# A change to a kernel

A Trainium2 kernel in Tile. Each change is traced through the code before it is run; then its result is given, and at the end why.

## The inputs

From the reference program:

~~~python
kernel_name = 'mk_conv_preact_d4_conv_nchw128_c5f77c'
~~~

The reference program's inputs, by name, type and shape:

~~~text
x: float32 [8, 128, 56, 56]
L0_conv_W_qkv: float32 [128, 384]
L0_conv_b_qkv: float32 [384]
L0_conv_lepe_w: float32 [128, 1, 3, 3]
L0_conv_lepe_b: float32 [128]
L0_conv_W_o: float32 [128, 128]
L0_conv_b_o: float32 [128]
L1_conv_gamma: float32 [128]
L1_conv_beta: float32 [128]
L1_conv_w_in: float32 [256, 128]
L1_conv_b_in: float32 [256]
L1_conv_w_ih: float32 [512, 256]
L1_conv_b_ih: float32 [512]
L1_conv_w_hh: float32 [512, 512]
L1_conv_b_hh: float32 [512]
L1_conv_w_out: float32 [128, 512]
L1_conv_b_out: float32 [128]
L2_conv_w3: float32 [128, 128, 3, 3]
L2_conv_w1: float32 [128, 128]
L2_conv_b: float32 [128, 128]
L3_conv_w1: float32 [128, 128, 3, 3]
L3_conv_w2: float32 [128, 128, 3, 3]
L3_conv_gamma1: float32 [128]
L3_conv_beta1: float32 [128]
L3_conv_mean1: float32 [128]
L3_conv_var1: float32 [128]
L3_conv_gamma2: float32 [128]
L3_conv_beta2: float32 [128]
L3_conv_mean2: float32 [128]
L3_conv_var2: float32 [128]
~~~

## The kernel

This version passes the check below. Parts that the changes do not touch are left out, as marked.

~~~python
import itertools
from contextlib import ExitStack
import ml_dtypes
import numpy as np
import concourse.bass as bass
import concourse.tile as tile
from concourse import mybir
from concourse._compat import with_exitstack
F32 = mybir.dt.float32
I32 = mybir.dt.int32
BF16 = mybir.dt.bfloat16
U32 = mybir.dt.uint32
# ... lines 13 to 15 left out
PSUM = bass.MemoryType.PSUM
P = 128
B = 8
HW = 56
NPX = HW * HW
NW = 7
WS = 8
NWIN = NW * NW
WPX = WS * WS
BLK = NW * WPX
NBLK = NPX // BLK
TOPK = 4
QSCALE = 128.0 ** -0.5
RIN, RH = 256, 512
KI, KH = RIN // P, RH // P
PW = HW + 2
EPS = 1e-5
NCH = 17
TC = 186
LEAD = NCH * TC - NPX
WARM = 56
CL = P // 4
# ... lines 38 to 40 left out
def conv_stack_kernel(ctx: ExitStack, tc: tile.TileContext, a: dict, out: bass.AP):
    nc = tc.nc
    const = ctx.enter_context(tc.tile_pool(name="const", bufs=1))
    xpool = ctx.enter_context(tc.tile_pool(name="x", bufs=1))
    small = ctx.enter_context(tc.tile_pool(name="small", bufs=2))
    dram = ctx.enter_context(tc.tile_pool(name="dram", bufs=1, space=bass.MemoryType.DRAM))
    X = xpool.tile([P, B, NPX], F32, name="X")
    xkeep = dram.tile([B, P, NPX], F32, name="xkeep")
    def load_const(name, shape, pool=None):
        t = (pool or const).tile(shape, F32, name=f"c_{name}", tag=f"c_{name}")
        nc.scalar.dma_start(t, a[name])
        return t
    def load_x(b, lo, hi, engine):
        cols = slice(lo * BLK, hi * BLK)
        engine.dma_start(X[:, b, cols], a["x"][b][:, cols])
    for lo, hi in ((0, 2), (2, 4), (4, 6), (6, 7)):
# ... lines 57 to 63 stand in the diff
    nc.vector.memset(eps, EPS)
    def inv_std(var, n, name):
        sd = small.tile([P, n], F32, name=f"sd_{name}", tag=f"sd{n}")
        nc.scalar.activation(sd, var, AF.Sqrt, bias=eps)
        r = small.tile([P, n], F32, name=f"r_{name}", tag=f"r{n}")
        nc.vector.reciprocal(r, sd)
        return sd, r
    def channel_stats(b, mv, name):
        st = small.tile([P, NBLK, 6], F32, name=f"st_{name}", tag="st")
        for i in range(NBLK):
            nc.vector.bn_stats(st[:, i, :], X[:, b, i * BLK : (i + 1) * BLK])
        nc.vector.bn_aggr(mv, st.rearrange("p i s -> p (i s)"))
    def group_stats(mean, var, n, psum, tag, name):
        pm = psum.tile([P, n], F32, name=f"pm_{name}", tag=tag)
        nc.tensor.matmul(pm, gavg, mean, start=True, stop=True)
        gm = small.tile([P, n], F32, name=f"gm_{name}", tag=f"gm{n}")
        nc.vector.tensor_copy(gm, pm)
        d = small.tile([P, n], F32, name=f"d_{name}", tag=f"d{n}")
        nc.vector.tensor_sub(d, mean, gm)
        e = small.tile([P, n], F32, name=f"e_{name}", tag=f"e{n}")
        nc.vector.tensor_mul(e, d, d)
        nc.vector.tensor_add(e, e, var)
        pv = psum.tile([P, n], F32, name=f"pv_{name}", tag=tag)
        nc.tensor.matmul(pv, gavg, e, start=True, stop=True)
        return gm, d, pv
    def group_norm(b, psum, tag, name, mv=None):
        if mv is None:
            mv = small.tile([P, 2], F32, name=f"mv_{name}", tag="mv")
            channel_stats(b, mv, name)
        gm, _, pv = group_stats(mv[:, 0:1], mv[:, 1:2], 1, psum, tag, name)
        _, r = inv_std(pv, 1, name)
        return gm, r
    keep = ctx.enter_context(tc.tile_pool(name="keep", bufs=1))
    broken = keep.tile([1, 1], I32, name="broken")
    bg = keep.tile([P, KH], F32, name="bg")
    held = keep.tile([P, KH * (NCH - 1) * B // 16], F32, name="held")
    between = ExitStack()
    samp = between.enter_context(tc.tile_pool(name="samp", bufs=2))
    with ExitStack() as l0:
        c0 = l0.enter_context(tc.tile_pool(name="c0", bufs=1))
        strip = l0.enter_context(tc.tile_pool(name="strip", bufs=2))
        win = l0.enter_context(tc.tile_pool(name="win", bufs=2))
        ps_s = l0.enter_context(tc.tile_pool(name="ps_s", bufs=1, space=PSUM))
        ps_t = l0.enter_context(tc.tile_pool(name="ps_t", bufs=1, space=PSUM))
        def load(name, shape, src, engine, dtype=F32):
# ... lines 109 to 115 left out
        for lo, hi in ((0, 4), (4, 7)):
# ... lines 117 to 127 left out
        RING = 6
        ring = c0.tile([P, 4 * RING + 1, P], F32, name="ring", tag="ring")
# ... lines 130 to 145 left out
        qs, ks, selrs, v3s, lepes, os_, st1, norms = {}, {}, {}, {}, {}, {}, {}, {}
# ... lines 147 to 151 left out
        def psum(shape, name, dtype=F32):
            pool, tag = begun[-1] if begun else next(banks)
            return pool.tile(shape, dtype, name=name, tag=tag)
        def store(wait, engine, dst, src):
# ... lines 156 to 159 left out
        def measure(b):
            st = norms[b] = {}
            mv = small.tile([P, 2], F32, name=f"mv0_{b}", tag="mv0", bufs=3)
            stt = small.tile([P, NBLK, 6], F32, name=f"st0_{b}", tag="st0", bufs=3)
            def stats(i):
                nc.vector.bn_stats(stt[:, i, :], X[:, b, i * BLK : (i + 1) * BLK])
                if i == NBLK - 1:
                    nc.vector.bn_aggr(mv, stt.rearrange("p i s -> p (i s)"))
            def mean_mm():
                st["pm"] = psum([P, 1], f"pm0_{b}")
                nc.tensor.matmul(st["pm"], gavg, mv[:, 0:1], start=True, stop=True)
            def mean_end():
                st["gm"] = small.tile([P, 1], F32, name=f"gm0_{b}", tag="gm0", bufs=4)
                nc.vector.tensor_copy(st["gm"], st["pm"])
                d = small.tile([P, 1], F32, name=f"d0_{b}", tag="d0")
                nc.vector.tensor_sub(d, mv[:, 0:1], st["gm"])
                st["e"] = small.tile([P, 1], F32, name=f"e0_{b}", tag="e0")
                nc.vector.tensor_mul(st["e"], d, d)
                nc.vector.tensor_add(st["e"], st["e"], mv[:, 1:2])
            def var_mm():
                st["pv"] = psum([P, 1], f"pv0_{b}")
                nc.tensor.matmul(st["pv"], gavg, st["e"], start=True, stop=True)
            def first_root():
                sd = small.tile([P, 1], F32, name="sd0", tag="sd1")
# ... lines 184 to 191 left out
                nc.vector.tensor_scalar(v, st["pv"], EPS, None, ALU.add)
# ... lines 193 to 201 left out
        def preparation(b):
            st = norms.pop(b)
            xm = samp.tile([P, NWIN], F32, name=f"xm_{b}", tag="xm", bufs=1)
            first = samp.tile([P, NWIN, WPX], F32, name="vp_first", tag="kT") if b == 0 else None
            kT = samp.tile([P, NWIN, WPX], F32, name=f"kT_{b}", tag="kT")
            ks[b] = kT
            def normalise(i, scalar=False):
                dst = xw[:, i * NW : (i + 1) * NW, :].rearrange("p j (u v) -> p j u v", v=WS)
                src = X[:, b, i * BLK : (i + 1) * BLK].rearrange("p (u j v) -> p j u v", u=WS, v=WS)
# ... lines 211 to 213 left out
                    nc.vector.tensor_scalar(dst, src, st["gm"], st["r"], ALU.subtract, ALU.mult)
# ... lines 215 to 217 left out
            def normal(i):
                normalise(i)
                sums(i)
# ... lines 221 to 351 left out
                nc.vector.scalar_tensor_tensor(X[:, b, cols], st["py"], bo, X[:, b, cols], ALU.add, ALU.add)
# ... lines 353 to 361 left out
        ET = mybir.EngineType
        known = {}
        landed = [tc.alloc_semaphore(f"landed{k}") for k in range(RING)]
# ... lines 365 to 395 left out
        def fetch(p, last=None):
            for W, t in itertools.product((2 * p, 2 * p + 1), range(TOPK)):
# ... lines 398 to 408 left out
                dma.then_inc(landed[W % RING], 16)
                tc.no_tile_sem_insts.add(dma.ins.name)
# ... lines 411 to 463 left out
        def values(p):
            s_ = pairs[p]
            flat = ring.rearrange("p s c -> p (s c)")
            for W in (2 * p, 2 * p + 1):
                nc.tensor.wait_ge(landed[W % RING], 16 * (TOPK - W % 2) * (W // RING + 1))
            po = s_["po"] = psum([P, 2, 2, WPX], f"po_{p}")
            for o in range(2):
                for h in range(2):
                    for c in range(2):
                        for g in range(4):
# ... lines 474 to 478 left out
                            tc.declare_no_dep(mm.ins, group=f"rows{2 * p + o}", reason="waits on landed")
# ... lines 480 to 482 left out
            t = s_["turned"] = win.tile([P, 2, 4, CL], F32, name=f"turned_{p}", tag="turned", bufs=1)
# ... lines 484 to 516 left out
        def job(ready, due, get, scalar=False, size=ONE, name=None, behind=()):
# ... lines 518 to 523 left out
        order.enter_context(tc.manual_schedule(engines={ET.PE, ET.Activation, ET.DVE, ET.Pool}))
        def warm(n, cols):
            t = psum([P, cols], "warm")
            zeros = vrow[0].rearrange("p u v -> p (u v)")
            for _ in range(n):
                nc.tensor.matmul(t, zeros[:, :P], zeros[:, :cols], start=True, stop=True)
# ... lines 530 to 532 left out
        stats, mean, var = made[measure, 0] = measure(0)
# ... lines 534 to 540 left out
        _, keys, image, pixels, means, route, normalise, sums = made[preparation, 0] = preparation(0)
# ... lines 542 to 630 left out
        for lo, hi, n, f in sorted(loose, key=lambda t: t[0]):
# ... lines 632 to 652 left out
        at = 2 + KI
# ... lines 654 to 670 left out
        def rest():
# ... lines 672 to 715 left out
    def warm(n, psum, tag):
        t = psum.tile([P, P], F32, name="warm", tag=tag)
        for _ in range(n):
            nc.tensor.matmul(t, gavg, gavg, start=True, stop=True)
    with ExitStack() as l1:
        c1 = l1.enter_context(tc.tile_pool(name="c1", bufs=1))
        pre = ExitStack()
        ps_1 = pre.enter_context(tc.tile_pool(name="ps_1", bufs=1, space=PSUM))
        whh, wih, win_t, wout = weights
        at = np.cumsum([0] + [n for _, n in VECTORS])
        gamma, beta, bin_, bih, bhh, bout = (vecs[:, lo:hi] for lo, hi in zip(at, at[1:]))
        borders = pre.enter_context(ExitStack())
        borders.enter_context(tc.manual_schedule(engines={mybir.EngineType.PE}))
# ... lines 729 to 735 left out
        gm, d, pv = group_stats(mean, var, B, ps_1, "pa", "l1")
        warm(14, ps_1, "pa")
        sd, r = inv_std(pv, B, "l1")
# ... lines 739 to 755 left out
        nc.scalar.activation(root, sdb, AF.Tanh)
        nc.vector.tensor_mul(rb, rb, gamma)
        scl = keep.tile([P, B], F32, name="scl")
        nc.vector.tensor_scalar(scl, r, rb, None, ALU.mult)
        pre.close()
        fast = ExitStack()
        row = fast.enter_context(tc.tile_pool(name="row", bufs=2))
        ps_r = fast.enter_context(tc.tile_pool(name="ps_r", bufs=1, space=PSUM))
        ps_a = fast.enter_context(tc.tile_pool(name="ps_a", bufs=1, space=PSUM))
        NC = NCH * B
        blocks = wih.rearrange("p k (f i c) -> p k i f c", i=2, c=P)
        mixed = c1.tile([P, 4, KH // 2, P], F32, name="mixed")
        nc.gpsimd.tensor_tensor(mixed[:, 0], blocks[:, 0, 1], blocks[:, 1, 1], ALU.add)
        nc.gpsimd.tensor_tensor(mixed[:, 1], mixed[:, 0], blocks[:, 0, 0], ALU.subtract)
        nc.gpsimd.tensor_tensor(mixed[:, 2], blocks[:, 0, 0], blocks[:, 0, 1], ALU.subtract)
        nc.gpsimd.tensor_tensor(mixed[:, 3], blocks[:, 1, 0], mixed[:, 1], ALU.subtract)
        def pieces(t):
            c = 0 if t >= LEAD else 1
            at = c * TC + t - LEAD
# ... lines 775 to 786 stand in the diff
        def known(s):
            return s - TC if s >= TC else None
        seam = row.tile([P, KH, NCH - 1, B], F32, name="seam", bufs=1)
        def centred(s):
            xn = row.tile([P, 2, NCH, B], F32, name=f"xn_{s}", tag="xn")
            for t in range(2):
                c, src = pieces(pixel(s) + t)
                if c:
                    nc.gpsimd.memset(xn[:, t, :c], 0.0)
                nc.gpsimd.tensor_tensor(
                    xn[:, t, c:], src,
                    ctr.rearrange("p (o b) -> p o b", o=1).broadcast_to((P, NCH - c, B)), ALU.subtract,
                )
                nc.gpsimd.tensor_tensor(
                    xn[:, t, c:], xn[:, t, c:],
                    scl.rearrange("p (o b) -> p o b", o=1).broadcast_to((P, NCH - c, B)), ALU.mult,
                )
            return xn
        def shrunk(s, xn):
            inp = row.tile([P, KI, 2, NC], F32, name=f"inp_{s}", tag="inp")
# ... lines 807 to 836 left out
        def gathered(s, f, q, g):
            (p1, p2, p6), (p7, p5, p3), p4 = (q[0][:, k] for k in range(3)), (q[1][:, k] for k in range(3)), q[2][:, 0]
            lo, hi = bg[:, 2 * f : 2 * f + 1], bg[:, 2 * f + 1 : 2 * f + 2]
# ... lines 840 to 848 left out
        def gates(s):
            return [row.tile([P, KH, NC], F32, name=f"g_{s + t}", tag="g", bufs=6) for t in range(2)]
# ... lines 851 to 854 left out
        def step(s, g, prev, hs):
            ps = [ps_r.tile([P, 2, NC], F32, name=f"ps_{s}_{f}", tag=f"ps{f}") for f in range(2)]
            def mm(f, ks):
# ... lines 858 to 865 left out
            def end(f, n):
                v = row.tile([P, 2, NC], F32, name=f"v_{s}_{f}", tag=f"v{f}")
                for i in range(0, 2, n):
                    to = hs[f][:, s % 2, i : i + n].rearrange("p k c b -> p k (c b)")
# ... lines 870 to 873 left out
                    nc.scalar.activation(to, x, AF.Tanh)
            if prev:
                for f in range(2):
                    mm(f, (0, 1))
            for f in range(2):
                if prev:
                    mm(f, (2, 3))
                end(f, 2 if f or known(s) is None else 1)
        def outputs(s, hs):
            po = ps_a.tile([P, 2, NCH, B], F32, name=f"po_{s}", tag="po")
            def part(ks):
                for k in ks:
                    nc.tensor.matmul(po, wout[:, k, :], hs[k // 2][:, :, k % 2], start=(k == 0), stop=(k == KH - 1))
            def end():
                part((2, 3))
                for t in range(2):
                    c, dst = pieces(pixel(s) + t)
                    nc.vector.scalar_tensor_tensor(dst, po[:, t, c:], bout, dst, ALU.add, ALU.add)
            return [lambda: part((0, 1)), end]
        with tc.manual_schedule(engines={ET.PE, ET.Activation, ET.DVE, ET.Pool}):
# ... lines 894 to 900 stand in the diff
            d, g = differences(0, inp), gates(0)
            gathered(0, 0, products(0, 0, inp, d), g)
            for s in range(0, END, 2):
                hs = [row.tile([P, 2, 2, NCH, B], F32, name=f"hs{f}_{s}", tag=f"hs{f}", bufs=3) for f in range(2)]
                more = s + 2 < FRESH
                if s >= FRESH:
                    g = [recall(s), recall(s + 1)]
                if more:
                    ahead = shrunk(s + 2, xn)
                if todo:
                    todo.pop(0)()
# ... lines 912 to 920 left out
                step(s, g[0], prev, hs)
                if todo:
                    todo.pop(0)()
                if more:
                    gathered(s + 2, 0, products(s + 2, 0, inp, d), nxt)
                step(s + 1, g[1], hs, hs)
                if pixel(s) + 2 == LEAD and s >= WARM:
# ... lines 928 to 937 stand in the diff
                if s >= WARM:
                    todo = outputs(s, hs)
                if s + 2 == WARM:
                    first = [row.tile([P, 2, 2, NCH, B], F32, name=f"first{f}", tag=f"hs{f}", bufs=3) for f in range(2)]
                    for f in range(2):
                        nc.vector.tensor_copy(first[f][:, 1, :, 1:, :], hs[f][:, 1, :, : NCH - 1, :])
                        nc.gpsimd.memset(first[f][:, 1, :, 0, :], 0.0)
                        nc.gpsimd.tensor_copy(seam[:, 2 * f : 2 * f + 2], hs[f][:, 1, :, : NCH - 1, :])
# ... lines 946 to 955 stand in the diff
        nc.gpsimd.tensor_mul(seam, seam, seam)
        nc.gpsimd.tensor_scalar(seam, seam, SEAM * SEAM, None, ALU.is_le)
        part = seam.rearrange("p k c b -> p (k c b)")
        while part.shape[1] > held.shape[1]:
            half = part.shape[1] // 2
            out_ = part[:, :half] if half > held.shape[1] else held
            nc.gpsimd.tensor_tensor(out_, part[:, :half], part[:, half:], ALU.mult)
            part = out_
        nc.scalar.activation(root, prev[1][:, 1, 1, 0, 0:1], AF.Sqrt, bias=eps, scale=0.0)
        fast.close()
    between.close()
    def convolutions(held=None):
# ... lines 968 to 974 stand in the diff
                    nc.gpsimd.memset(p[:, 0:PW:PW - 1, :], 0.0)
                    nc.gpsimd.memset(p[:, :, 0:PW:PW - 1], 0.0)
                else:
                    nc.gpsimd.memset(p[:, :, 0:PW:PW - 1, :], 0.0)
                return p
# ... lines 980 to 994 stand in the diff
            bnv = few.tile([P, 2, 4], F32, name="bnv")
            for k in range(2):
                for v, n in enumerate(("gamma", "beta", "mean", "var")):
                    nc.sync.dma_start(
                        bnv[:, k, v : v + 1], a[f"L3_conv_{n}{k + 1}"].rearrange("(p o) -> p o", o=1)
# ... lines 1000 to 1073 stand in the diff
                nc.vector.scalar_tensor_tensor(
                    X[:, b, cols], pcs.pop(n).rearrange("p u v -> p (u v)"), bsum, X[:, b, cols], ALU.add, ALU.add
                )
            def transformed(name):
                w = pool2.tile([P, 9, P], F32, name=f"t_{name}", tag="t")
                nc.sync.dma_start(w, a[name])
                u = c2.tile([P, 3, 6, P], F32, name=f"u_{name}", tag=f"u_{name}")
# ... lines 1081 to 1083 left out
                def first():
                    dve.tensor_scalar(at[:, 0], g[:, 0], 0.25, None, ALU.mult)
                    dve.tensor_copy(at[:, 5], g[:, 2])
                return u, [
                    first,
# ... lines 1089 to 1091 left out
                    lambda: dve.scalar_tensor_tensor(at[:, 4], g[:, 2], 4.0, g[:, 0], ALU.mult, ALU.add),
                    lambda: dve.scalar_tensor_tensor(at[:, 3], g[:, 1], 2.0, at[:, 4], ALU.mult, ALU.add),
# ... lines 1094 to 1097 left out
            def batch_norms():
                for k, (sc, sh) in enumerate(bn):
                    ga, be, me, va = (bnv[:, k, v : v + 1] for v in range(4))
                    sd = few.tile([P, 1], F32, name=f"sdb{k}", tag="sdb")
# ... lines 1102 to 1117 left out
            mv3 = few.tile([P, B, 2], F32, name="mv3", bufs=1)
            st3 = few.tile([P, NBLK, 6], F32, name="st3", bufs=1)
            def stats3(b, i):
                nc.vector.bn_stats(st3[:, i, :], X[:, b, i * BLK : (i + 1) * BLK])
                if i == NBLK - 1:
                    nc.vector.bn_aggr(mv3[:, b, :], st3.rearrange("p i s -> p (i s)"))
# ... lines 1124 to 1127 left out
            def scales(gm, sd, lo, hi):
                r, off = rs[:, lo:hi], offs[:, lo:hi]
                nc.vector.reciprocal(r, sd)
                nc.vector.tensor_tensor(off, gm, r, ALU.mult)
                nc.vector.tensor_scalar(off, off, -1.0, None, ALU.mult)
                nc.vector.tensor_scalar(shs[:, lo:hi], off, bn[1][1], None, ALU.add)
# ... lines 1134 to 1138 left out
            def six(dst, src, func, bias, scale):
                rows = lambda t: t.rearrange("p k (r t) -> p k r t", t=H4)
                nc.scalar.activation(dst[:, 1:5], src, func, bias=bias, scale=scale)
                to, of = rows(dst), rows(src)
                nc.scalar.activation(to[:, 0, :, 1:], of[:, 3, :, : H4 - 1], func, bias=bias, scale=scale)
                nc.scalar.activation(to[:, 5, :, : H4 - 1], of[:, 0, :, 1:], func, bias=bias, scale=scale)
            def part3(k):
                return parts3[k % 2][:, :, : (CUT[k + 1] - CUT[k]) * H4]
            def normal3(b, k):
                cols = slice((CUT[k] - 1) * HW, (CUT[k + 1] - 1) * HW)
                six(part3(k), X[:, b, cols].rearrange("p (x k) -> p k x", k=4), AF.Identity,
# ... lines 1150 to 1211 stand in the diff
                    if (b, i) == (1, 4):
                        batch_norms()
                    if i == 0 and b in (1, 3):
                        weights.append(transformed(f"w{(b + 1) // 2}c_t"))
                    if 1 <= b <= 4 and i >= 3:
                        for f in weights[-1][1][i - 3 + 4 * ((b - 1) % 2) :][:1]:
                            f()
            (ua, _), (ub, _) = weights
            p2.close()
            c3 = l2.enter_context(tc.tile_pool(name="c3", bufs=1))
            blk = l2.enter_context(tc.tile_pool(name="blk", bufs=2))
            ps_w = l2.enter_context(tc.tile_pool(name="ps_w", bufs=6, space=PSUM))
            va = padded(c3, "va", [P, 6, PW, H4])
            vb = padded(c3, "vb", [P, 6, PW, H4])
# ... lines 1226 to 1252 left out
            def products(u, v, i, name):
                pc = []
                for pair in ((1, 3), (2, 4), (0, 5)):
                    bank = ps_w.tile([P, 2, 256], F32, name=f"{name}_{pair[0]}", tag="pw")[:, :, : RB * H4]
# ... lines 1257 to 1282 left out
            class Rest:
                def mean_mm(self):
                    self.pm = ps_g.tile([P, B - 1], F32, name="pm_rest", tag="pg")
                    nc.tensor.matmul(self.pm, gavg, mv3[:, 1:, 0], start=True, stop=True)
                def mean_end(self):
                    self.gm, self.e = (few.tile([P, B - 1], F32, name=f"{k}_rest", bufs=1) for k in "ge")
                    nc.vector.tensor_copy(self.gm, self.pm)
                    nc.vector.tensor_sub(self.e, mv3[:, 1:, 0], self.gm)
                    nc.vector.tensor_mul(self.e, self.e, self.e)
                    nc.vector.tensor_add(self.e, self.e, mv3[:, 1:, 1])
                def var_mm(self):
                    self.pv = ps_g.tile([P, B - 1], F32, name="pv_rest", tag="pg")
                    nc.tensor.matmul(self.pv, gavg, self.e, start=True, stop=True)
                def root(self):
                    sd = few.tile([P, B - 1], F32, name="sd_rest", bufs=1)
                    nc.scalar.activation(sd, self.pv, AF.Sqrt, bias=eps)
                    scales(self.gm, sd, 1, B)
# ... lines 1300 to 1306 left out
            def block(u, v, i, name, small=lambda: None, first=None):
# ... lines 1308 to 1311 left out
                if first:
                    settle(middle)
                    settle(waiting)
                    first()
# ... lines 1316 to 1318 left out
            def layer3(b, begin):
                more, rest = b + 1 < B, Rest()
                for i in range(NB):
                    name = f"pc3a_{b}_{i}"
                    small = {2: rest.mean_mm, 3: rest.var_mm}.get(i) if b == 0 else None
                    y = block(ua, va, i, name, small or (lambda: None), begin.get(i))
                    def relu(i=i, y=y, name=name):
                        mid = edges[i % 2]
                        six(mid, y, AF.Relu, bn[0][1], bn[0][0])
                        outer, inner, ends = column_sums(vb, 1 + i * RB, mid, name)
                        outer()
                        middle.append(inner)
# ... lines 1331 to 1337 stand in the diff
                        if i == 3:
                            behind.append(rest.root)
                for i in range(NB):
                    name = f"pc3b_{b}_{i}"
                    y = block(ub, vb, i, name)
                    def affine(i=i, y=y, name=name):
                        u = blk.tile([P, RB * H4, 4], F32, name=f"u_{name}", tag="u")
                        flat, cols = u.rearrange("p x k -> p (x k)"), slice(i * RB * HW, (i + 1) * RB * HW)
                        n = 1 if more or i + 1 < NB else 2
                        def part(h):
                            x = slice(h * (RB * H4 // n), (h + 1) * (RB * H4 // n))
                            nc.scalar.activation(
                                u[:, x], y[:, :, x].rearrange("p k x -> p x k"), AF.Identity,
                                bias=shs[:, b : b + 1], scale=bn[1][0],
                            )
                        def residual(h):
                            w = flat.shape[1] // n
                            f, x = flat[:, h * w : (h + 1) * w], X[:, b, cols][:, h * w : (h + 1) * w]
                            nc.vector.scalar_tensor_tensor(f, x, rs[:, b : b + 1], f, ALU.mult, ALU.add)
                            nc.vector.scalar_tensor_tensor(f, f, 0.0, x, ALU.max, ALU.add)
                            (nc.sync, nc.scalar)[h].dma_start(out[b][:, cols][:, h * w : (h + 1) * w], f)
                        for h in range(n):
                            part(h)
                            waiting.append(lambda h=h: residual(h))
                        if more:
# ... lines 1363 to 1365 left out
                            waiting.extend((inner, ends))
                    behind.append(affine)
            with ExitStack() as order:
                if held is not None:
                    order.enter_context(tc.manual_schedule(engines={ET.PE, ET.Activation, ET.DVE, ET.Pool}))
                for k in range(2):
                    outer, inner, ends = into_va("begin", k, nc.vector, True)
# ... lines 1373 to 1379 stand in the diff
                for fs in (behind, middle, waiting):
                    settle(fs)
    convolutions(held)
    flag = nc.values_load(broken[0:1, 0:1], min_val=0, max_val=1,
                          skip_runtime_bounds_check_because="the result of a comparison")
    with tc.If(flag > 0):
        for b in range(B):
            nc.sync.dma_start(X[:, b, :], xkeep[b])
        with ExitStack() as l1:
            c1 = l1.enter_context(tc.tile_pool(name="c1b", bufs=1))
            sequential_rnn(tc, a, X, c1, *rnn_weights(nc, c1, a), bine, bg, bout, ctr, scl)
# ... lines 1391 to 1401 left out
def sequential_rnn(tc, a, X, c1, win_t, wih, whh, wout, bine, bg, bout, ctr, scl):
    nc = tc.nc
    with ExitStack() as st:
        seq = st.enter_context(tc.tile_pool(name="seq", bufs=1))
        row = st.enter_context(tc.tile_pool(name="seqrow", bufs=2))
# ... lines 1407 to 1410 left out
def _sequential_rnn(tc, a, X, c1, row, ps_r, ps_h, ps_a, win_t, wih, whh, wout, bine, bg, bout, ctr, scl):
# ... lines 1412 to 1421 left out
    RB = HW * B
# ... lines 1423 to 1459 left out
    def outputs(off, h):
        u = next(uid)
        state = {}
        def mm(k):
# ... lines 1464 to 1472 left out
    def recur(i, between):
# ... lines 1474 to 1476 left out
        for t in range(HW):
            src, at = (hs[i], t - 1) if t else (hs[1 - i], HW - 1)
# ... lines 1479 to 1485 left out
            for f in range(2):
                part = row.tile([P, RH // 2], F32, name=f"part_{u}_{t}_{f}", tag=f"part{f}")
# ... lines 1488 to 1494 left out
            while todo and (len(between) - len(todo)) * every <= t:
                todo.pop(0)()
        for step in todo:
            step()
    def row_pair(off, last):
        recur(0, gate_inputs(off + HW, xg[1]))
        recur(1, outputs(off, hs[0]) + ([] if last else gate_inputs(off + 2 * HW, xg[0])))
        for step in outputs(off + HW, hs[1]):
# ... lines 1503 to 1505 left out
    npair = HW // 2
    with tc.For_i(0, npair - 1, 1) as i:
        row_pair(i * (2 * HW), False)
    row_pair((npair - 1) * 2 * HW, True)
ORDER = np.arange(P).reshape(CL, 4).T.reshape(P)
def _layouts(inputs):
    g = {k: np.asarray(v) for k, v in inputs.items()}
    ch = np.arange(P)
# ... lines 1514 to 1519 stand in the diff
        g["L0_conv_lepe_w"].reshape(4, CL, 3, 3).transpose(1, 3, 2, 0)
    )
    a = {
        "x": g["x"][:, ORDER].reshape(B, P, NPX),
        "lepe_d": lepe.reshape(3 * CL, 3, 4, CL),
        "w_in_t": g["L1_conv_w_in"].T[ORDER],
# ... lines 1526 to 1532 stand in the diff
        "ident": np.eye(P, dtype=ml_dtypes.bfloat16),
        "gavg": (ORDER[:, None] // 4 == ORDER[None, :] // 4).astype(one) / one(4),
        "hmask": (ch[:, None] // 16 % 2 == np.arange(2)[None, :]).astype(one),
        "hsum": (ch[:, None] % 32 == np.arange(B)[None, :]).astype(one),
        "m1": (~same).astype(one),
    }
    for name in ("b_qkv", "lepe_b"):
# ... lines 1540 to 1566 left out
~~~

## The check

Each version is built for the chip and then run in the instruction-level simulator with its race detector on. The run must end, and the outputs must be finite and agree with the reference within bounds. A version can fail by a data race, a semaphore race, a deadlock, NaN or inf, wrong values, a read of memory that it has not written, or a refusal by the build. The simulator fills memory that was never written with NaN and refuses most reads of bytes that still belong to an earlier tile. Tile gives a tile its slot at its first write; tiles of one tag take their slots in the order in which the code first writes them, while other ready work may be reordered; a deadlock over slots is found when the kernel is built.

## Change 1, to the kernel above

~~~diff
--- before.py
+++ after.py
@@ -57,7 +57,7 @@
         load_x(0, lo, hi, nc.sync)
     gavg = load_const("gavg", [P, P])
     mv1 = const.tile([P, B, 2], F32, name="mv1")
-    st2 = const.tile([P, 8, 6], F32, name="st2")
+    st2 = const.tile([P, B, 8, 6], F32, name="st2")
     root = const.tile([P, 1], F32, name="root")
     vecs = const.tile([P, 14], F32, name="vecs")
     eps = const.tile([P, 1], F32, name="eps")
@@ -775,12 +775,15 @@
             return c, X[:, :, at : at + (NCH - 1 - c) * TC + 1 : TC].rearrange("p b c -> p c b")
         CHUNK = 32
         cuts = list(range(0, TC, CHUNK)) + [TC]
-        own_, rest = X[:, 0, : TC - LEAD], X[:, 0, TC - LEAD :].rearrange("p (c t) -> p c t", t=TC)
-        tiles = [rest[:, :, lo:hi] for lo, hi in zip(cuts, cuts[1:])]
-        tiles.insert(-1, own_[:, : cuts[-2] - LEAD])
-        tiles.append(own_[:, cuts[-2] - LEAD :])
-        def stats(j):
-            nc.vector.bn_stats(st2[:, j, :], tiles[j])
+        SPANS = len(cuts) + 1
+        def stats(b, j):
+            own_, rest = X[:, b, : TC - LEAD], X[:, b, TC - LEAD :].rearrange("p (c t) -> p c t", t=TC)
+            if j in (SPANS - 3, SPANS - 1):
+                part = own_[:, : cuts[-2] - LEAD] if j == SPANS - 3 else own_[:, cuts[-2] - LEAD :]
+            else:
+                k = j - (j == SPANS - 2)
+                part = rest[:, :, cuts[k] : cuts[k + 1]]
+            nc.vector.bn_stats(st2[:, b, j, :], part)
         kept = dram.tile([WARM, P, KH, NCH, B], F32, name="kept")
         def pixel(s):
             return TC - WARM + s if s < WARM else s - WARM
@@ -894,7 +897,7 @@
             END = WARM + TC
             FRESH = TC
             prev, todo = None, []
-            done = cuts[1:-1]
+            done, known_ = cuts[1:-1], []
             xn = centred(0)
             inp = shrunk(0, xn)
             xn = centred(2)
@@ -928,10 +931,12 @@
                     for f in range(2):
                         nc.gpsimd.memset(hs[f][:, 1, :, 0, :], 0.0)
                 if done and s >= WARM and pixel(s) > done[0] + 1:
-                    stats(len(cuts) - 2 - len(done))
-                    if len(done) == 1:
-                        stats(len(cuts) - 2)
+                    spans = [len(cuts) - 2 - len(done)] + [SPANS - 3] * (len(done) == 1)
+                    known_.extend((b, j) for b in range(B) for j in spans)
                     done.pop(0)
+                for b, j in known_[: 1 if len(done) else 2]:
+                    stats(b, j)
+                del known_[: 1 if len(done) else 2]
                 prev = hs
                 if more:
                     g = nxt
@@ -946,10 +951,9 @@
                     prev = first
             for part in todo:
                 part()
-            assert not done and len(tiles) <= 8
-            for j in range(len(tiles) - 2, len(tiles)):
-                stats(j)
-        known = st2[:, : len(tiles), :]
+            assert not done and not known_ and SPANS == 8
+            for j in range(SPANS - 2, SPANS):
+                stats(0, j)
         for f in range(2):
             part = seam[:, 2 * f : 2 * f + 2]
             nc.gpsimd.tensor_sub(part, prev[f][:, 1, :, : NCH - 1, :], part)
@@ -968,7 +972,7 @@
         with ExitStack() as l2:
             c2 = l2.enter_context(tc.tile_pool(name="c2", bufs=1))
             few = l2.enter_context(tc.tile_pool(name="few", bufs=2))
-            ps_g = l2.enter_context(tc.tile_pool(name="ps_g", bufs=2, space=PSUM))
+            ps_g = l2.enter_context(tc.tile_pool(name="ps_g", bufs=1, space=PSUM))
             def padded(pool, name, shape):
                 p = pool.tile(shape, F32, name=name, tag=name)
                 if len(shape) == 3:
@@ -980,15 +984,14 @@
             pad3 = padded(c2, "pad3", [P, PW, PW])
             p2 = ExitStack()
             pool2 = p2.enter_context(tc.tile_pool(name="pool2", bufs=1))
-            ps_c = p2.enter_context(tc.tile_pool(name="ps_c", bufs=4, space=PSUM))
+            ps_c = p2.enter_context(tc.tile_pool(name="ps_c", bufs=7, space=PSUM))
+            turned = [padded(pool2, f"turned{j}", [P, PW, PW]) for j in range(3)]
             pads = [pad3, padded(pool2, "pad2", [P, PW, PW])]
-            g3 = pool2.tile([3 * CL, 4, PW * PW], F32, name="g3")
-            w3 = pool2.tile([3 * CL, 3, 4, CL], F32, name="w3")
+            w1, m1, wm = (pool2.tile([P, P], F32, name=n) for n in ("w1", "m1", "wm"))
+            for t, n in ((w1, "w1_t"), (m1, "m1"), (wm, "w3_m")):
+                nc.sync.dma_start(t, a[n])
+            w3 = pool2.tile([P, 2, 4, CL], F32, name="w3")
             nc.sync.dma_start(w3, a["w3_c"])
-            w1 = pool2.tile([P, P], F32, name="w1")
-            nc.sync.dma_start(w1, a["w1_t"])
-            m1 = pool2.tile([P, P], F32, name="m1")
-            nc.sync.dma_start(m1, a["m1"])
             bmat = pool2.tile([P, P], F32, name="bmat")
             nc.sync.dma_start(bmat, a["L2_conv_b"])
             bsum = few.tile([P, 1], F32, name="bsum")
@@ -1000,74 +1003,120 @@
                     )
             bns = few.tile([P, 2, 2], F32, name="bns")
             bn = [(bns[:, k, 0:1], bns[:, k, 1:2]) for k in range(2)]
-            rows3 = g3.rearrange("p r (u v) -> p r u v", v=PW)
-            CH = (0, 10, 18, 34, 50, PW)
-            class Norm:
-                def __init__(self, b, name, st=None):
-                    self.b, self.name = b, name
-                    self.mv = few.tile([P, 2], F32, name=f"mv_{name}", tag="mv2", bufs=3)
-                    self.st = few.tile([P, NBLK, 6], F32, name=f"st_{name}", tag="st2") if st is None else st
-                    self.known = st is not None
-                def stats(self, i):
-                    if not self.known:
-                        nc.vector.bn_stats(self.st[:, i, :], X[:, self.b, i * BLK : (i + 1) * BLK])
-                    if i == NBLK - 1:
-                        nc.vector.bn_aggr(self.mv, self.st.rearrange("p i s -> p (i s)"))
+            gm2, rs2, of2 = (few.tile([P, B], F32, name=n, bufs=1) for n in ("gm2", "rs2", "of2"))
+            class Groups:
+                def __init__(self, mv, gm, name):
+                    self.mv, self.gm, self.name, self.n = mv, gm, name, mv.shape[1]
+                def small(self, kind):
+                    return few.tile([P, self.n], F32, name=f"{kind}_{self.name}", tag=f"{kind}_{self.name}", bufs=1)
                 def mean_mm(self):
-                    self.pm = ps_g.tile([P, 1], F32, name=f"pm_{self.name}", tag="pg")
-                    nc.tensor.matmul(self.pm, gavg, self.mv[:, 0:1], start=True, stop=True)
+                    self.pm = ps_g.tile([P, self.n], F32, name=f"pm_{self.name}", tag="pg")
+                    nc.tensor.matmul(self.pm, gavg, self.mv[:, :, 0], start=True, stop=True)
                 def mean_end(self):
-                    self.gm = few.tile([P, 1], F32, name=f"gm_{self.name}", tag="gm2")
                     nc.vector.tensor_copy(self.gm, self.pm)
-                    self.e = few.tile([P, 1], F32, name=f"e_{self.name}", tag="e2")
-                    nc.vector.tensor_sub(self.e, self.mv[:, 0:1], self.gm)
+                    self.e = self.small("e")
+                    nc.vector.tensor_sub(self.e, self.mv[:, :, 0], self.gm)
                     nc.vector.tensor_mul(self.e, self.e, self.e)
-                    nc.vector.tensor_add(self.e, self.e, self.mv[:, 1:2])
+                    nc.vector.tensor_add(self.e, self.e, self.mv[:, :, 1])
                 def var_mm(self):
-                    self.pv = ps_g.tile([P, 1], F32, name=f"pv_{self.name}", tag="pg")
+                    self.pv = ps_g.tile([P, self.n], F32, name=f"pv_{self.name}", tag="pg")
                     nc.tensor.matmul(self.pv, gavg, self.e, start=True, stop=True)
                 def root(self):
-                    self.sd = few.tile([P, 1], F32, name=f"sd_{self.name}", tag="sd2")
+                    self.sd = self.small("sd")
                     nc.scalar.activation(self.sd, self.pv, AF.Sqrt, bias=eps)
+            class Norms(Groups):
+                def __init__(self, lo, hi):
+                    self.lo, self.hi = lo, hi
+                    mv = few.tile([P, hi - lo, 2], F32, name=f"mv_l2_{lo}", tag=f"mv_l2_{lo}", bufs=1)
+                    super().__init__(mv, gm2[:, lo:hi], f"l2_{lo}")
+                def stats(self, b):
+                    if held is None:
+                        st = few.tile([P, NBLK, 6], F32, name=f"st_l2_{b}", tag="st2")
+                        for i in range(NBLK):
+                            nc.vector.bn_stats(st[:, i, :], X[:, b, i * BLK : (i + 1) * BLK])
+                    else:
+                        st = st2[:, b]
+                        for j in range(SPANS - 2, SPANS) if b else ():
+                            stats(b, j)
+                    nc.vector.bn_aggr(self.mv[:, b - self.lo], st.rearrange("p i s -> p (i s)"))
                 def invert(self):
-                    self.r = few.tile([P, 1], F32, name=f"r_{self.name}", tag="r2")
-                    nc.vector.reciprocal(self.r, self.sd)
-                def normal(self, cs):
-                    if cs[0] == 0:
-                        self.invert()
-                    lo, hi = max(CH[cs[0]], 1), min(CH[cs[-1] + 1], PW - 1)
-                    nc.vector.tensor_scalar(
-                        pads[self.b % 2][:, lo:hi, 1 : 1 + HW],
-                        X[:, self.b, (lo - 1) * HW : (hi - 1) * HW].rearrange("p (u v) -> p u v", v=HW),
-                        self.gm, self.r, ALU.subtract, ALU.mult,
-                    )
-            def spread(b, c):
-                flat = pads[b % 2].rearrange("p u v -> p (u v)")
-                lo, hi = CH[c] * PW, CH[c + 1] * PW
-                for r in range(4):
-                    for k in range(3):
-                        n = hi - lo - k
-                        dst = g3[k * CL : (k + 1) * CL, r, lo : lo + n]
-                        src = flat[r * CL : (r + 1) * CL, lo + k : lo + k + n]
-                        if r == k:
-                            nc.scalar.copy(dst, src)
-                        else:
-                            (nc.sync, nc.gpsimd)[(r + k) % 2].dma_start(dst, src)
+                    at = slice(self.lo, self.hi)
+                    nc.vector.reciprocal(rs2[:, at], self.sd)
+                    nc.vector.scalar_tensor_tensor(of2[:, at], self.gm, -1.0, rs2[:, at], ALU.mult, ALU.mult)
+            CHUNKS = ((0, 18), (18, 34), (34, 50), (50, PW))
+            BEGIN = ((0, 10), (10, 18), *CHUNKS[1:])
+            def inside(b, rows):
+                lo, hi = max(rows[0], 1), min(rows[1], PW - 1)
+                return lo, hi, X[:, b, (lo - 1) * HW : (hi - 1) * HW].rearrange("p (u v) -> p u v", v=HW)
+            def plain(b, rows, scalar=True):
+                lo, hi, x = inside(b, rows)
+                dst = pads[b % 2][:, lo:hi, 1 : 1 + HW]
+                if scalar:
+                    nc.scalar.activation(dst, x, AF.Identity, bias=of2[:, b : b + 1], scale=rs2[:, b : b + 1])
+                else:
+                    nc.vector.tensor_scalar(dst, x, gm2[:, b : b + 1], rs2[:, b : b + 1], ALU.subtract, ALU.mult)
+            def swapped(b, rows, h):
+                lo, hi, x = inside(b, rows)
+                to, of = slice(64 * h, 64 * h + 64), slice(64 - 64 * h, 128 - 64 * h)
+                nc.scalar.activation(
+                    turned[1][to, lo:hi, 1 : 1 + HW], x[of], AF.Identity,
+                    bias=of2[of, b : b + 1], scale=rs2[of, b : b + 1],
+                )
+            def shifted2(b, rows, k, direct=False):
+                lo, hi, x = inside(b, rows)
+                for j in (0, 2):
+                    c = (k + 1 + j) % 4
+                    to, of = slice(k * CL, (k + 1) * CL), slice(c * CL, (c + 1) * CL)
+                    if direct:
+                        nc.vector.tensor_scalar(
+                            turned[j][to, lo:hi, 1 : 1 + HW], x[of],
+                            gm2[of, b : b + 1], rs2[of, b : b + 1], ALU.subtract, ALU.mult,
+                        )
+                    else:
+                        (nc.sync, nc.gpsimd)[j // 2].dma_start(
+                            turned[j][to, rows[0] : rows[1], :], pads[b % 2][of, rows[0] : rows[1], :]
+                        )
             pcs = {}
-            def within(n):
-                i = n % NBLK
-                pcs[n] = ps_c.tile([P, WS, HW], F32, name=f"pc2_{n}", tag="pc")
-                for dy in range(3):
-                    for r in range(4):
-                        nc.tensor.matmul(
-                            pcs[n][r * CL : (r + 1) * CL], w3[:, dy, r, :],
-                            rows3[:, r, i * WS + dy : i * WS + dy + WS, :HW], start=(dy == 0), stop=False,
-                        )
-            def between(n):
-                b, i = divmod(n, NBLK)
-                nc.tensor.matmul(
-                    pcs[n], w1, pads[b % 2][:, 1 + i * WS : 1 + (i + 1) * WS, 1 : 1 + HW], start=False, stop=True
-                )
+            RING = [(y, x) for y in range(3) for x in range(3) if (y, x) != (1, 1)]
+            ROWS, LAG, passed = 4, 5, {}
+            mark = few.tile([1, 1], F32, name="mark", bufs=1)
+            DONE = [(LAG * k + 2) // 3 for k in range(ROWS)]
+            def after(late, early):
+                tc.add_manual_dep(
+                    late, early.name,
+                    mybir.DependencyInfo(mybir.DependencyClass.Sync, mybir.DependencyReason.DATA),
+                    reason="row tiles share a bank",
+                )
+            def taps(t):
+                for s in range(3 * t, 3 * t + 3):
+                    left = False
+                    for k in range(ROWS):
+                        n, part = divmod(s - LAG * k, 3)
+                        if not 0 <= n < B * NBLK:
+                            continue
+                        b, i = divmod(n, NBLK)
+                        if part == k == 0:
+                            pcs[n] = ps_c.tile([P, WS, HW], F32, name=f"pc2_{n}", tag="pc")
+                        own = slice(k * CL, (k + 1) * CL)
+                        for c in range(4):
+                            if part == 0:
+                                w, src, y, x = w1[own, c * CL : (c + 1) * CL], pads[b % 2], 1, 1
+                            else:
+                                w, (y, x) = w3[own, part - 1, c, :], RING[2 * k + part - 1]
+                                src = pads[b % 2] if c == k else turned[(c - k - 1) % 4]
+                            mm = nc.tensor.matmul(
+                                pcs[n][c * CL : (c + 1) * CL], w,
+                                src[own, i * WS + y : (i + 1) * WS + y, x : x + HW],
+                                start=(k == 0 and part == 0), stop=(k == ROWS - 1 and part == 2),
+                                skip_group_check=True,
+                            )
+                            if k and part == c == 0:
+                                after(mm.ins, passed[s - (LAG - 2)])
+                        left = left or (part == 2 and k < ROWS - 1)
+                    if left:
+                        token = nc.gpsimd.memset(mark, 0.0)
+                        after(token.ins, mm.ins)
+                        passed[s] = token.ins
             def add(n):
                 b, i = divmod(n, NBLK)
                 cols = slice(i * BLK, (i + 1) * BLK)
@@ -1150,62 +1199,85 @@
                     offs[:, b : b + 1], rs[:, b : b + 1])
             ET = mybir.EngineType
             weights, verdict = [], None
-            norms = [Norm(0, "l2_0", known if held is not None else None), Norm(1, "l2_1")]
+            first, second, others = Norms(0, 1), Norms(1, 2), Norms(2, B)
+            few3 = Groups(mv3[:, 0:1, :], few.tile([P, 1], F32, name="gm3", bufs=1), "l3_0")
+            LAST = B * NBLK - 4
             with ExitStack() as order:
                 if held is not None:
                     order.enter_context(tc.manual_schedule(engines={ET.PE, ET.Activation, ET.DVE, ET.Pool}))
-                for i in range(NBLK):
-                    norms[0].stats(i)
-                warm(8, ps_g, "pg")
-                norms[0].mean_mm()
-                norms[0].mean_end()
-                norms[0].var_mm()
-                warm(26, ps_g, "pg")
-                norms[1].stats(0)
-                norms[0].root()
-                for c in range(5):
-                    norms[0].normal([c])
-                    spread(0, c)
+                first.stats(0)
+                warm(8, ps_c, "pc")
+                first.mean_mm()
+                first.mean_end()
+                first.var_mm()
+                warm(26, ps_c, "pc")
                 nc.vector.tensor_mul(w1, w1, m1)
+                nc.vector.tensor_mul(m1, wm, m1)
+                nc.vector.tensor_sub(wm, wm, m1)
+                nc.vector.tensor_add(w1, w1, wm)
+                first.root()
+                first.invert()
+                for n, rows in enumerate(BEGIN):
+                    plain(0, rows, False)
+                    swapped(0, rows, 0)
+                    if n < 2:
+                        shifted2(0, rows, 0, True)
+                    swapped(0, rows, 1)
                 nc.vector.tensor_reduce(bsum, bmat, AX.X, ALU.add)
-                for i in range(1, NBLK):
-                    norms[1].stats(i)
-                for n in range(B * NBLK):
-                    b, i = divmod(n, NBLK)
-                    if i == 0 and b + 2 <= B:
-                        norms.append(Norm((b + 2) % B, f"l2_{b + 2}"))
-                    then = norms[b + 1]
-                    within(n)
-                    if i == 1:
-                        then.mean_mm()
-                        then.mean_end()
-                    if i == 2:
-                        then.var_mm()
-                        then.root()
-                    if n % 2:
-                        between(n - 1)
-                        between(n)
-                        add(n - 1)
+                starts = (0, 1, 2, 4, 6)
+                for _, n, k in sorted((starts[n] + k, n, k) for n in range(5) for k in range(4)):
+                    if n > 1 or k:
+                        shifted2(0, BEGIN[n], k)
+                second.stats(1)
+                for t in range(B * NBLK + DONE[-1]):
+                    b, i = divmod(t, NBLK)
+                    taps(t)
+                    if t == 0:
+                        second.mean_mm()
+                        second.mean_end()
+                    if t == 1:
+                        second.var_mm()
+                        second.root()
+                        second.invert()
+                    if t < 6:
+                        others.stats(2 + t)
+                    if t == 6:
+                        others.mean_mm()
+                        others.mean_end()
+                    if t == 7:
+                        others.var_mm()
+                        others.root()
+                        others.invert()
+                    n = t - DONE[-1]
+                    if n >= 0:
                         add(n)
-                    if i == 3 and b + 1 < B:
-                        then.normal([0, 1])
-                        then.normal([2])
-                        then.normal([3, 4])
-                    if b + 1 == B and i == 2:
+                    if 0 < n <= LAST:
+                        stats3(*divmod(n - 1, NBLK))
+                    for to in (b, b + 1):
+                        if not 1 <= to < B:
+                            continue
+                        at = t - NBLK * (to - 1)
+                        if 2 <= at <= 5:
+                            plain(to, CHUNKS[at - 2])
+                        for rows, i0, free in zip(CHUNKS, (0, 2, 4, 6), (2, 4, 6, 6)):
+                            for h in range(2):
+                                if at == free + DONE[2 * h + 1]:
+                                    swapped(to, rows, h)
+                            if at - free in DONE:
+                                shifted2(to, rows, DONE.index(at - free))
+                    if (b, i) == (B - 2, 3):
+                        few3.mean_mm()
+                        few3.mean_end()
+                    if (b, i) == (B - 2, 4):
+                        few3.var_mm()
+                        few3.root()
+                        scales(few3.gm, few3.sd, 0, 1)
+                    if (b, i) == (B - 1, 3):
                         for part in parts3:
                             nc.gpsimd.memset(part[:, 0, 0 :: H4], 0.0)
                             nc.gpsimd.memset(part[:, 5, H4 - 1 :: H4], 0.0)
-                    if b + 1 == B and i == 3:
-                        scales(then.gm, then.sd, 0, 1)
-                    if b + 1 == B and i in (4, 5):
+                    if b == B - 1 and i in (4, 5):
                         normal3(0, i - 4)
-                    if b + 1 < B:
-                        for c in {3: (0, 1), 4: (2,), 6: (3, 4)}.get(i, ()):
-                            spread(b + 1, c)
-                    if b + 2 <= B:
-                        norms[b + 2].stats(i)
-                    if b >= 2 and n + 1 < B * NBLK:
-                        stats3(b - 1, i)
                     if held is not None and b == 1 and i in (3, 5):
                         verdict = verdict or judge()
                         verdict[i == 5]()
@@ -1331,7 +1403,7 @@
                         waiting.append(ends)
                     behind.append(relu)
                     if b == 0:
-                        for k in {0: range(4), 1: range(4, NBLK)}.get(i, ()):
+                        for k in {0: range(LAST % NBLK, NBLK)}.get(i, ()):
                             stats3(B - 1, k)
                         if i == 2:
                             rest.mean_end()
@@ -1373,7 +1445,6 @@
                     for f in (inner, outer, ends):
                         f()
                     normal3(0, k + 2)
-                stats3(B - 2, NBLK - 1)
                 begin = {k - 2: lambda k=k: [f() for f in into_va("begin", k)] for k in (2, 3)}
                 for b in range(B):
                     layer3(b, {} if b else begin)
@@ -1514,6 +1585,7 @@
     one = np.float32
     same = ORDER[:, None] % 4 == ORDER[None, :] % 4
     conv = lambda w: w[ORDER][:, ORDER].transpose(1, 2, 3, 0).reshape(P, 9, P)
+    ring = [n for n in range(9) if n != 4]
     w3 = conv(g["L2_conv_w3"]).reshape(4, CL, 3, 3, 4, CL)
     lepe = np.zeros((3, CL, 3, 4, CL), one)
     lepe[:, np.arange(CL), :, :, np.arange(CL)] = (
@@ -1526,7 +1598,9 @@
         "w_ih_t": g["L1_conv_w_ih"].T,
         "w_hh_t": g["L1_conv_w_hh"].T,
         "w_out_t": g["L1_conv_w_out"].T[:, ORDER],
-        "w3_c": np.stack([w3[r, :, :, :, r, :] for r in range(4)]).transpose(3, 1, 2, 0, 4).reshape(3 * CL, 3, 4, CL),
+        "w3_c": np.stack([w3[r, :, :, :, r, :] for r in range(4)]).reshape(4, CL, 9, CL)[:, :, ring]
+        .reshape(4, CL, 4, 2, CL).transpose(2, 1, 3, 0, 4).reshape(P, 2, 4, CL),
+        "w3_m": conv(g["L2_conv_w3"])[:, 4],
         "w1_t": g["L2_conv_w1"].T[ORDER][:, ORDER],
         "w1c_t": conv(g["L3_conv_w1"]),
         "w2c_t": conv(g["L3_conv_w2"]),
~~~

### Trace

1. Hunks, in order.
- `st2` becomes [P,8,8,6], 1344 B more per partition in `const`.
- `stats(b, j)` works per image, `SPANS = 8`.
- `known_` queues the span statistics inside the recurrence; `known` is removed.
- `ps_g` goes to 1 bank, `ps_c` to 7; `turned[0..2]` and `wm` replace `g3`; `w3` is [P,2,4,32].
- `Groups`/`Norms`, `plain`, `swapped`, `shifted2`, `taps` (row-tiled matmuls, `mark` tokens on GpSimd, manual Sync edges).
- The main loop runs t = 0..60; `LAST = 52`.
- The `stats3` remainder is moved.
- Host side: `w3_c` has a new layout, `w3_m` is new.

2. Are the spans complete before `bn_aggr`? `cuts` = 0,32,…,160,186 and LEAD = 26. j = 0..4 give k = j; j = 5 is `own_[:, :134]`; j = 6 gives k = 5; j = 7 is `own_[:, 134:]`. These are the old `tiles`, in the old order. The first trigger is pixel 34, s = 90: 8 entries, one per trip, empty at s = 104. The last is pixel 162, s = 218: spans [4, 5], 16 entries at 2 per trip, empty at s = 232, and the loop ends at s = 240. The assert holds. Spans 6 and 7 come after the loop for image 0 and in `Norms.stats` for images 1..7, so all of `st2[:, b]` is written before its read.

3. PSUM banks. 1 + 7 = 8, later 1 + 6. The old 2 + 6 = 8 shows that `ps_g` has one tag. A `pc` tile is 448 fp32, within a bank. `DONE` = [0,2,4,5]. Tile n opens at t = n and `add(n)` frees it at t = n+5, so 6 are live in 7 slots. With one `pg` slot, each `pm` is read in `mean_end` before `var_mm`, and each `pv` in `root` before the next `pm` (in the main loop at t = 0/1, 6/7, 45/46). `judge` is left out; no printed `pg` tile falls in t = 10..12.

4. Written-bits. `start=(k == 0 and part == 0)` is set for c = 0..3, each on its own quadrant. The Trainium skill, "PSUM — Partial Sum Buffer", says a first matmul clears bits only in the quadrants it writes, so the four groups are independent. All 448 columns get their bits set, and later matmuls accumulate.

5. Do two row tiles meet in one bank? Row k−1 ends tile n at s = 3n+5k−3. Row k starts at s = 3n+5k and waits on `passed[s - 3]`, the same step. There `part == 2 and k < ROWS - 1` sets `left`, so the key exists (n=0, k=1: `passed[2]`; n=55, k=3: `passed[177]`). The token waits on the last `mm` of that step. The Trainium skill, "TensorE: Matmul & The Clock Gate", states that matmuls start and end in program order, so this covers row k−1, and c = 1..3 start behind the waiting c = 0. Within a step the four rows hold different n, hence different banks. The same notes allow tile positions 0/32/64/96 matching the operands' start partitions, which `own` and the c slice give. Every edge points back in program order under `manual_schedule`, so no cycle forms.

6. Weights. `w3_c` has axes (k, in, part, r, out), tap `ring[2k+part]`, and `ring` index y·3+x matches `RING`. `shifted2` puts group c = (k+1+j)%4 in quadrant k of `turned[j]`; `taps` picks j = (c−k−1)%4. `swapped` puts group (k+2)%4 in `turned[1]`. The centre weight is `w1*m1 + wm - wm*m1`: w1 off the diagonal blocks, the centre tap on them, since `ORDER[i] % 4 = i // 32`. All nine taps plus the 1×1 term appear once.

7. Operands of the partition moves. `swapped` on ScalarE reads 64 partitions from 64 or 0 with bias and scale on `of`. The direct `tensor_scalar` has one SBUF tensor input, with scalars starting on the same partition as `x[of]`. The DMAs are SBUF to SBUF, fp32 on both sides, partition on dim 0. `padded` zeroes both borders of each `turned`; image 0 is covered by direct writes (k=0, n<2) and DMAs (`n > 1 or k`) in `turned[0]` and `turned[2]`, and by `swapped` in `turned[1]`.

8. Is `turned` overwritten early or read early? Row k reads quadrant k for block i from offset [0,2,3,5][k] to `DONE[k]`. Chunk (0,18) is last read by old block 2, (18,34) by block 4, the others by block 6; the writes come at `free + DONE[k]` (`shifted2`) and `free + DONE[2 * h + 1]` (`swapped`), after `taps(t)`. For the new image, block i starts at `at` = 7+i+offset. Tightest cases: chunk (34,50), h=0, written at 8, needed by row 0 of block 4 at 11; h=1 written at 11, needed by row 2 of block 4 at 14, while block 3 stops at row 33. All writes fall at `at` ≤ 11, inside the 0..13 that `(b, b + 1)` covers.

9. `X` and `pads`. `add` first changes image `to` at `at` = 12, after the last `swapped` at 11. `pads[to % 2]` held image to−2, whose blocks 2, 4, 6 finish at `at` = 0, 2, 4; `plain` writes the chunks at 2, 3, 4 (after `taps`), 5. `shifted2` reads them at 2, 4, 6, 6 or later. `rs2` and `of2` are written at t = 1 for image 1 (first use t = 2) and t = 7 for images 2..7 (first use t = 9).

10. Layer-3 statistics. `stats3(*divmod(n - 1, NBLK))` follows `add(n-1)`. `mv3[:, 0]` is done at t = 12, before `few3` at t = 45; `batch_norms` at t = 11 precedes `scales`. n−1 reaches 51 = (7,2), and `range(3, 7)` finishes image 7. (6,6) comes at t = 54, which replaces the removed call.

11. The `parts3` memsets run at t = 52 and `normal3(0, 0)` at t = 53 after `taps`. Row 3 of block (6,6) still reads `pad3` rows 49..57 at t = 53, between the two. This matters only if `parts3` lies over those rows of `pad3`; its definition is left out.

12. SBUF. `turned` takes 40368 B against 53824 B for `g3`, so layer 2 shrinks. The totals of the earlier phases, which carry the larger `st2`, cannot be formed.

13. No printed line yields a certain fault. The open points are the placement of `parts3` (wrong values if it overlaps) and the space of the earlier phases. The riskiest new access is row tile k accumulating into the bank that row k−1 has just left, closed by `after(mm.ins, passed[s - (LAG - 2)])` together with `after(token.ins, mm.ins)`. The version is expected to pass.

Verdict before the run: it passes the check (chance of passing: 66 in 100).

### Result

The version passed the check.

## Why change 1 passed

A near version failed with a data race:

~~~text
PsumBankConflict: PSUM bank conflict (core 0): PE WRITE(pc2_0_47104) and the earlier PE WRITE(pc2_0_47104) both use PSUM bank 2, partitions 0-31, and nothing orders them: the earlier instruction is PE instruction #20264 and engine PE is only synchronized with PE instructions through #20229. PSUM collision: two Tensor Engine matmuls from different row tiles (stationary operands at SBUF partitions 0 and 32, tiling mode 32x32) write the same PSUM bank quadrant (partitions 0-31 and 0-31) without ordering. The PE array runs different row tiles of one tiling mode concurrently; on trn2 this is NRT error 1004 (PSUM_COLLISION) at 4 or more fp32 columns per matmul and silently wrong sums at 1-2 column [cut]
~~~

From that version to this one (the hunks that bear on the fault; 5 others are left out):

~~~diff
--- before.py
+++ after.py
@@ -1079,10 +1079,18 @@
             pcs = {}
             RING = [(y, x) for y in range(3) for x in range(3) if (y, x) != (1, 1)]
-            ROWS, left = 4, {}
-            DONE = [(4 * k + 2) // 3 for k in range(ROWS)]
+            ROWS, LAG, passed = 4, 5, {}
+            mark = few.tile([1, 1], F32, name="mark", bufs=1)
+            DONE = [(LAG * k + 2) // 3 for k in range(ROWS)]
+            def after(late, early):
+                tc.add_manual_dep(
+                    late, early.name,
+                    mybir.DependencyInfo(mybir.DependencyClass.Sync, mybir.DependencyReason.DATA),
+                    reason="row tiles share a bank",
+                )
             def taps(t):
                 for s in range(3 * t, 3 * t + 3):
+                    left = False
                     for k in range(ROWS):
-                        n, part = divmod(s - 4 * k, 3)
+                        n, part = divmod(s - LAG * k, 3)
                         if not 0 <= n < B * NBLK:
                             continue
@@ -1104,11 +1112,10 @@
                             )
                             if k and part == c == 0:
-                                tc.add_manual_dep(
-                                    mm.ins, left.pop((k - 1, n)).name,
-                                    mybir.DependencyInfo(mybir.DependencyClass.Sync, mybir.DependencyReason.DATA),
-                                    reason="another row tile adds to the bank",
-                                )
-                        if part == 2 and k < ROWS - 1:
-                            left[k, n] = mm.ins
+                                after(mm.ins, passed[s - (LAG - 2)])
+                        left = left or (part == 2 and k < ROWS - 1)
+                    if left:
+                        token = nc.gpsimd.memset(mark, 0.0)
+                        after(token.ins, mm.ins)
+                        passed[s] = token.ins
             def add(n):
                 b, i = divmod(n, NBLK)
~~~

The weakest place is `taps`, where four row tiles (stationary operands at partitions 0, 32, 64, 96) accumulate into one `pcs[n]` bank. The deciding rule comes from the Trainium skill, "PSUM — Partial Sum Buffer", and the message agrees with it: two matmuls from different row tiles of one tiling mode must not write one bank quadrant at once, and software has to order them.

The near version put its Sync edge directly between two matmuls, `mm.ins` on `left.pop((k - 1, n))`. The message shows row tiles 0 and 32 writing partitions 0-31 of `pc2_0` in bank 2, likely row 0's and row 1's `c = 0` matmuls. The earlier write is PE instruction #20264, and PE was synchronized only through #20229. So that edge left no covering wait, likely because both ends lie on TensorE; the message does not give the reason.

The passing version routes the order through GpSimd. `after(token.ins, mm.ins)` makes the `memset` of `mark` wait for the step's last matmul. `after(mm.ins, passed[s - (LAG - 2)])` makes row k's first matmul wait for that token. With `LAG = 5`, row k−1 leaves tile n at s = 3n+5k−3 and row k enters at s = 3n+5k, so `passed[s - 3]` is the right token (`passed[2]` first, `passed[177]` last). No run shown here has the tokens with a lag of 4.

The trace in hindsight. Step 5 decided it, and step 13 named the two `after` lines that close the risk. Step 5 did not ask why the order passes through a GpSimd token; the near run shows that a direct matmul-to-matmul edge left the bank unordered. Steps 3 (`judge`), 11 (`parts3`) and 12 (space of the earlier phases) rested on left-out lines. The result settles that the build finds room with the larger `st2` and eight banks, and that the `parts3` writes at t = 52 and 53 spoil no checked value. It settles nothing about the chip.

To carry over. When a change lets matmuls from different row tiles of one tiling mode accumulate into one PSUM bank quadrant, check that the hand-over is a real wait on the earlier matmul's completion, here through another engine's instruction, or an explicit drain, and recount that the token's step is not before the one where the earlier row leaves the tile.
